# A change to a kernel

A Trainium2 kernel in raw Bass. Each change is traced through the code before it is run; then its result is given, and at the end why.

## The inputs

From the reference program:

~~~python
kernel_name = 'mk_gnn_resnorm_d4_gnn_r16_1fafc5'
~~~

The reference program's inputs, by name, type and shape:

~~~text
x: float32 [3125, 96]
src: int32 [53125]
dst: int32 [53125]
edge_attr_32: float32 [53125, 32]
L1_gnn_W1_msg: float32 [96, 96]
L1_gnn_W1_edge: float32 [32, 96]
L1_gnn_W1_root: float32 [96, 96]
L1_gnn_b1: float32 [96]
L1_gnn_W2_msg: float32 [96, 96]
L1_gnn_W2_edge: float32 [32, 96]
L1_gnn_W2_root: float32 [96, 96]
L1_gnn_b2: float32 [96]
L3_gnn_W1: float32 [96, 96]
L3_gnn_b1: float32 [96]
L3_gnn_gn_weight: float32 [96]
L3_gnn_gn_bias: float32 [96]
L3_gnn_gn_mean_scale: float32 [96]
L3_gnn_W2: float32 [96, 96]
L3_gnn_b2: float32 [96]
~~~

## The kernel

This version passes the check below. Parts that the changes do not touch are left out, as marked.

~~~python
import concourse.bass as bass
from concourse import mybir
from contextlib import ExitStack, contextmanager
F32 = mybir.dt.float32
F16 = mybir.dt.float16
BF16 = mybir.dt.bfloat16
I32 = mybir.dt.int32
ALU = mybir.AluOpType
ACT = mybir.ActivationFunctionType
X_AXIS = mybir.AxisListType.X
N, F, E = 3125, 96, 53125
P = 125
T = N // P
C = E // P
SRC_MID = N // 2
# ... lines 16 to 19 left out
W = 5
S = P // W
NW = N // W
Q = 128
# ... lines 24 to 28 left out
RB = 5
# ... lines 30 to 33 left out
STEPS_AT = 9
ATW = N + 3
BLK = 4
# ... lines 37 to 43 stand in the diff
EP = NE_T * ET
CH = 104
GT = 4
GW = GT * ET
# ... lines 48 to 53 stand in the diff
RING = 13
# ... lines 55 to 61 stand in the diff
CLEARED = 16
AE = 4 * 32
HP = 80
NPREP = 50
DEEP = 3
PREP = 32 * E // (HP * NPREP)
WHOLE = P // 16 * 16
class Chain:
    def __init__(self, eng, sem):
        self.eng, self.sem, self.n = eng, sem, 0
# ... lines 72 to 84 left out
def build(nc, x, src, dst, src_cols, ea_t, w, out):
    top = ExitStack()
    with top:
        def keep(name, shape, dt):
            return top.enter_context(nc.sbuf_tensor(name, shape, dt))
        def sem(name):
            return top.enter_context(nc.semaphore(name))
        table = keep("counts", [128, T, ATW], F16)
        at = table[0:P, :, :]
        ident = keep("ident", [128, 128], F32)
        ident16 = keep("ident16", [128, 128], F16)
# ... lines 96 to 109 left out
        xs_d = nc.dram_tensor("state_parked", (P, T, F), F32).ap()
        ctx = dict(nc=nc, sem=sem, at=at, table=table, ident=ident, ident16=ident16, dinv=dinv, dinv_lo=dinv_lo, dsqrt=dsqrt,
# ... lines 112 to 115 left out
        ctx["ea_d"] = nc.dram_tensor("attr_halves", (2, 32, E), F16).ap()
# ... lines 117 to 121 left out
        xs = rows[:, :, :].bitcast(F32)[0:P, :, :]
        build_counts(ctx, src, dst, xs, x)
        with ExitStack() as st:
            hs = hop_state(ctx, st, "l0", teleports=False)
            stored = hops(ctx, "l0", hs, xs, 1.0, 0.0, 2, norm=xs, out=xs_d, halves=AttrHalves(ctx, st, "l0a"), later=True)
        convs_at = -(-nc.sbuf_base // 32) * 32
        ctx["wide"] = nc.alloc_sbuf_tensor_at("l2_wide", [P, N], F32, offset=convs_at)
        xs2 = nc.alloc_sbuf_tensor_at("x_state_back", [P, T, F], F32, offset=convs_at + BACK_AT)
        with ExitStack() as s1:
# ... lines 131 to 136 left out
            result = ConvResult(ctx, "c1r", rows)
            with phase_semaphores(nc) as phase_sem:
                result.root = ctx["root"]
                edge_conv(ctx, "c1", y, result, head, phase_sem, ends=True)
                head.begin("c2h", "W2_edge")
                with ExitStack() as st:
                    node_product(ctx, "c2w", result.res[0:P, :, :], "W2_msg", "W2_root", "b2", y16=y, conv=result, head=head)
            result = ConvResult(ctx, "c2r", rows)
            second = ExitStack()
            result.root = ctx["wide"][:, 0:T * F].rearrange("p (t f) -> p t f", f=F)
            result.state, result.parked, result.s_state = xs2, xs_d, [sem(f"c2r_state{g}") for g in range(T // G)]
            edge_conv(ctx, "c2", y, result, head, second.enter_context(phase_semaphores(nc)))
        xs = xs2
        keep("wide_and_state", [128, BACK_AT // 4 + T * F], F32)
# ... lines 151 to 159 stand in the diff
def node_view(dram):
    return dram.rearrange("(t p) f -> p t f", p=P)
def build_counts(c, src, dst, xs, x):
    nc, at, table, ident, ident16 = c["nc"], c["at"], c["table"], c["ident"], c["ident16"]
    deg = c["deg"]
    with ExitStack() as st:
        sem = st.enter_context(phase_semaphores(nc))
        def sb(name, shape, dt=F32):
            return st.enter_context(nc.sbuf_tensor(f"b_{name}", shape, dt))
        def spare(k, cols, dt, rows=P, skip=0):
            wide = 1 if dt in (F16, BF16) else 2
# ... lines 171 to 183 left out
        pv, pvf, first = sb("pv", [P, 1], I32), sb("pvf", [P, 1]), sb("first", [P, 1])
# ... lines 185 to 203 left out
        count = spare(6, NW, F32, 1)
# ... lines 205 to 210 left out
        ring = st.enter_context(nc.psum_tensor("count_ps", [128, RB, BANK], F32))
        ps_key = st.enter_context(nc.psum_tensor("key_ps", [128, BANK], F32))
        ps_misc = st.enter_context(nc.psum_tensor("misc_ps", [128, BANK], F32))
# ... lines 214 to 241 left out
        with nc.Block() as block:
# ... lines 243 to 366 left out
            def _(pe):
# ... lines 368 to 373 left out
                for i in range(GT):
                    last = pe.transpose(ps_misc[0:ET, i * CH:(i + 1) * CH], by_tile_f[:, i, :], ident[0:CH, 0:CH])
# ... lines 376 to 388 left out
                def own(m):
                    lo, hi = m * BW * W, min((m + 1) * BW * W, N)
                    by_dst = ring[:, m % RB, 0:T * (hi - lo)].rearrange("p (d t) -> p t d", t=T)
                    for t in range(lo // P, (hi - 1) // P + 1):
                        a, b = max(lo, t * P), min(hi, (t + 1) * P)
                        last = pe.matmul(by_dst[:, t, a - lo:b - lo], ident16[0:P, :], ident16[0:P, a - t * P:b - t * P],
# ... lines 395 to 397 left out
                for t in range(T):
                    pe.wait_ge(s_hot, t + 1)
                    for s in range(S):
# ... lines 401 to 404 left out
                        last = pe.matmul(ring[:, m % RB, w * P:(w + 1) * P], low[:, t % 2, s, :], hot[:, t % 2, s, 0:P],
                                         start=(w == 0), stop=False, skip_group_check=True)
                        if w == BW - 1 or n == NW - 1:
                            last = own(m)
                        if n in marks:
                            last.then_inc(s_pe, 1)
                    if t in TURN_AT:
                        turn(TURN_AT.index(t) + 1)
                    if t == DIGIT_AT:
                        pe.wait_ge(s_digit, 1)
                        for k in range(T):
                            ks = slice(k % GN * S, (k % GN + 1) * S)
                            pe.matmul(ps_deg[0:P, k:k + 1], digit[:, k // GN, ks, :].rearrange("p n d -> p (n d)"),
                                      ones[:, 0:1], start=(k == 0), stop=False, skip_group_check=True)
                def on_window(r, t, j, n, m):
                    pe.wait_ge(s_hot2, m + 1)
                    pe.matmul(ps_key[:, 0:P], low_f[:, :], hot_f[:, :], start=True, stop=True)
                    pe.matmul(ps_deg[0:P, 0:T], digit_f[:, bass.ds((P - W) - j * W, P)], tile_f[:, bass.ds((T - 1) - t, T)],
                              start=False, stop=True, skip_group_check=True).then_inc(s_bank2, 1)
# ... lines 424 to 426 left out
                rounds_and_windows(pe, on_window)
                pe.wait_ge(s_tri, 2)
# ... lines 429 to 434 stand in the diff
                def tile_of(out, a, size):
                    ch(v.tensor_scalar(out, a, float(size // 2), 1.0 / size, ALU.subtract, ALU.mult))
# ... lines 437 to 441 left out
                v.memset(at[:, :, N:ATW], 0.0)
                v.wait_ge(s_lane, 2)
                ch(v.tensor_scalar(ident[:, :], lane[:, :], row_no[:, :], None, ALU.is_equal))
                v.tensor_copy(ident16[:, :], ident[:, :])
# ... lines 446 to 450 left out
                v.sem_inc(s_ident, 1)
                v.wait_ge(s_dst, 32)
                ch(v.tensor_copy(first[:, :], di[:, 0:1]))
                v.tensor_scalar(below, edge_dst, first[:, :], None, ALU.is_gt).then_inc(s_below, 1)
# ... lines 455 to 495 left out
                steps, done = ceiling(), 0
                for t in range(T):
# ... lines 498 to 502 left out
                    for k, one_hot, width in ((0, low, 128), (1, hot, HOT)):
                        last = v.tensor_tensor(one_hot[:, t % 2, :, :].rearrange("p s (h k) -> p s h k", k=2),
# ... lines 505 to 512 left out
                    if STEPS_AT <= t < STEPS_AT + 6:
                        if done:
                            v.wait_ge(s_ceil, done)
                        next(steps).then_inc(s_ceil, 1)
                        done += 1
                def on_window(r, t, j, n, m):
                    v.wait_ge(s_bank2, m + 1)
                    v.sem_inc(s_gate, 1)
                    v.wait_ge(s_flush, n_banks)
                    to = at[:, :, bass.ds(n * W, W)]
                    v.tensor_tensor(to, to, ps_key[0:P, 0:P].rearrange("p (d t) -> p t d", t=T), ALU.add).then_inc(s_added, 1)
# ... lines 524 to 534 left out
                ch(v.tensor_scalar(e, e, -0.5, 1.5, ALU.mult, ALU.add))
                ch(v.tensor_tensor(c["dinv"][:, :], y, e, ALU.mult))
                v.tensor_scalar(c["dinv_lo"][:, :], c["dinv"][:, :], LO, None, ALU.mult)
# ... lines 538 to 543 stand in the diff
    nc = c["nc"]
    def sb(name, shape, dt):
# ... lines 546 to 559 stand in the diff
        def sb(name, dt):
            return st.enter_context(c["nc"].sbuf_tensor(f"{tag}_{name}", [HP, DEEP, PREP], dt))
        self.zeros = st.enter_context(c["nc"].sbuf_tensor(f"{tag}_zeros", [ET, GT * F], F32))
        self.s_zeros, self.s_cleared = c["sem"](f"{tag}_zeros"), c["sem"](f"{tag}_cleared")
        self.scan_v = c["scan_d"][0:EP, :].rearrange("(g p j) f -> g p (j f)", j=GT, p=ET)
        self.raw, self.hi, self.lo = sb("raw", F32), sb("hi", F16), sb("lo", F16)
        self.s_raw, self.s_put_hi, self.s_put_lo = (
            [c["sem"](f"{tag}_{n}{k}") for k in range(DEEP)] for n in ("raw", "put_hi", "put_lo"))
        self.s_hi, self.s_lo = c["sem"](f"{tag}_hi"), c["sem"](f"{tag}_lo")
        self.from_d = c["ea_t"].rearrange("r e -> (r e)").rearrange("(p c) -> p c", p=HP)
        self.to_d = [c["ea_d"][k, :, :].rearrange("r e -> (r e)").rearrange("(p c) -> p c", p=HP) for k in range(2)]
    def sync(self, sp):
        def load(n):
            sp.dma_start(self.raw[:, n % DEEP, :], self.from_d[:, n * PREP:(n + 1) * PREP]).then_inc(self.s_raw[n % DEEP], 16)
        for n in range(DEEP):
            load(n)
        for n in range(NPREP):
            at_n = slice(n * PREP, (n + 1) * PREP)
            if n < CLEARED:
                sp.wait_ge(self.s_zeros, 1)
                sp.dma_start(self.scan_v[EP // GW - 1 - n, :, :], self.zeros[:, :]).then_inc(self.s_cleared, 16)
            sp.wait_ge(self.s_hi, n + 1)
            sp.dma_start(self.to_d[0][:, at_n], self.hi[:, n % DEEP, :]).then_inc(self.s_put_hi[n % DEEP], 16)
            sp.wait_ge(self.s_lo, n + 1)
            if n + DEEP < NPREP:
                load(n + DEEP)
            sp.dma_start(self.to_d[1][:, at_n], self.lo[:, n % DEEP, :]).then_inc(self.s_put_lo[n % DEEP], 16)
    def stored(self, sp):
        sp.wait_ge(self.s_cleared, 16 * CLEARED)
        for k in range(DEEP):
            for s in (self.s_put_hi[k], self.s_put_lo[k]):
                sp.wait_ge(s, 16 * len(range(k, NPREP, DEEP)))
# ... lines 592 to 609 left out
class RowNorm:
    def __init__(self, c, st, tag, xs, sq, n=G):
        self.c, self.xs, self.n = c, xs, n
        nc = c["nc"]
        self.sq = sq
        self.mean, self.var, self.y, self.e = (
            st.enter_context(nc.sbuf_tensor(f"{tag}_{k}", [P, n], F32)) for k in ("mean", "var", "y", "e"))
        self.s_mid, self.s_sq, self.s_var, self.s_root = (c["sem"](f"{tag}_{k}") for k in ("mid", "sq", "var", "root"))
        self.groups = 0
    def centre(self, v, ch, g, h):
        x = self.xs[:, g * self.n:(g + 1) * self.n, :]
        ch(v.tensor_tensor(x, x, h, ALU.add))
        ch(v.reduce_sum(self.mean[:, :], x, X_AXIS))
        ch(v.tensor_scalar(self.mean[:, :], self.mean[:, :], 1.0 / F, None, ALU.mult))
        v.tensor_tensor(x, x, bc(self.mean[:, :], F), ALU.subtract).then_inc(self.s_mid, 1)
    def spread(self, v, ch, g):
        v.wait_ge(self.s_sq, g + 1)
        ch(v.reduce_sum(self.var[:, :], self.sq, X_AXIS))
        v.tensor_scalar(self.var[:, :], self.var[:, :], 1.0 / F, EPS, ALU.mult, ALU.add).then_inc(self.s_var, 1)
    def scale(self, v, ch, g):
        x = self.xs[:, g * self.n:(g + 1) * self.n, :]
        v.wait_ge(self.s_root, g + 1)
        ch(v.reciprocal(self.y[:, :], self.y[:, :]))
        newton(v, ch, self.y[:, :], self.e[:, :], self.var[:, :])
        return v.tensor_tensor(x, x, bc(self.y[:, :], F), ALU.mult)
    def scalar(self, act, g):
        act.wait_ge(self.s_mid, g + 1)
        act.activation(self.sq, self.xs[:, g * self.n:(g + 1) * self.n, :], ACT.Square).then_inc(self.s_sq, 1)
        act.wait_ge(self.s_var, g + 1)
        act.activation(self.y[:, :], self.var[:, :], ACT.Sqrt).then_inc(self.s_root, 1)
class TileNorm:
    def __init__(self, c, st, tag, xs, junk):
        self.xs, self.junk = xs, junk
        nc = c["nc"]
        self.total, self.less, self.sq = (st.enter_context(nc.sbuf_tensor(f"{tag}_{k}", [P, T], F32)) for k in ("total", "less", "sq"))
        self.var, self.y, self.e = (st.enter_context(nc.sbuf_tensor(f"{tag}_{k}", [P, G], F32)) for k in ("var", "y", "e"))
        self.s_x, self.s_sum, self.s_less, self.s_sq, self.s_var, self.s_root = (
            c["sem"](f"{tag}_{k}") for k in ("x", "sum", "less", "sq", "var", "root"))
# ... lines 648 to 663 left out
    def finish(self, v, ch, g):
# ... lines 665 to 667 left out
        for k in range(G):
            t = g * G + k
            last = v.tensor_scalar(self.xs[:, t, :], self.xs[:, t, :], self.less[:, t:t + 1], self.y[:, k:k + 1], ALU.add, ALU.mult)
        return last
# ... lines 672 to 674 left out
    ch(v.tensor_scalar(e, e, -0.5, 1.5, ALU.mult, ALU.add))
    ch(v.tensor_tensor(y, y, e, ALU.mult))
def hops(c, tag, h, x0, keep, teleport, count, norm=None, bias=None, out=None, halves=None, later=False):
# ... lines 678 to 691 stand in the diff
                    one(hop, t, hop * T + t + 1, hop == count - 1)
# ... lines 693 to 699 stand in the diff
            def _(sp):
                if halves:
                    halves.sync(sp)
                if bias:
                    sp.dma_start(b_sb[:, :], row_vector(c, bias, P)).then_inc(s_b, 16)
                if out is not None:
                    for g in range(NG):
                        sp.wait_ge(s_out, g + 1)
                        for ps in (slice(0, WHOLE), slice(WHOLE, P)):
                            sp.dma_start(out[ps, g * G:(g + 1) * G, :], norm[ps, g * G:(g + 1) * G, :]).then_inc(s_stored, 16)
                    if not later:
                        sp.wait_ge(s_stored, 32 * NG)
                if halves:
                    halves.stored(sp)
# ... lines 714 to 723 stand in the diff
                        if t == 0:
# ... lines 725 to 739 stand in the diff
                    gs = slice(g * G, (g + 1) * G)
                    act.wait_ge(s_pre, g + 1)
                    act.activation(u[0][:, gs, 0:F], uf[:, gs, :], ACT.Copy, scale=1.0 / LO).then_inc(s_prehi, 1)
                if xa is not None:
# ... lines 744 to 750 stand in the diff
                    if not last_hop:
# ... lines 752 to 758 stand in the diff
                            rn.total_of(act, t - 1)
                        if t >= 2:
                            rn.squares_of(act, t - 2)
                        if t >= G + 2 and t % G == 2:
                            rn.root_of(act, t // G - 1)
                program(one)
                if rn:
                    rn.total_of(act, T - 1)
                    rn.squares_of(act, T - 2)
                    rn.squares_of(act, T - 1)
                    rn.root_of(act, NG - 1)
            @block.vector
            def _(v):
# ... lines 772 to 782 left out
                ch(v.scalar_tensor_tensor(cf[:, :], dinv[:, :], LO * keep, dinv[:, :], ALU.mult, ALU.mult))
                v.tensor_scalar(cl[:, :], cf[:, :], 1.0 / LO, None, ALU.mult).then_inc(s_cl, 1)
                v.wait_ge(s_cl, 1)
                v.wait_ge(s_prehi, NG + 1 if xa is not None else NG)
                if bias:
                    v.wait_ge(s_b, 16)
                if bias:
                    for g in range(NG):
# ... lines 791 to 801 stand in the diff
                        v.wait_ge(s_hi, n)
                        v.scalar_tensor_tensor(u[(hop + 1) % 2][:, t, F:2 * F], u[(hop + 1) % 2][:, t, 0:F], -LO,
                                               uf[:, t, :], ALU.mult, ALU.add).then_inc(s_u, 1)
                        return
                    if xa is not None:
                        v.wait_ge(s_uf, n)
                    if rn is None:
                        v.tensor_scalar(uf[:, t, :], uf[:, t, :], c["dsqrt"][:, t:t + 1], None, ALU.mult)
                        return
                    v.scalar_tensor_tensor(norm[:, t, :], uf[:, t, :], c["dsqrt"][:, t:t + 1], norm[:, t, :],
                                           ALU.mult, ALU.add).then_inc(rn.s_x, 1)
# ... lines 813 to 816 left out
                    if t >= G + 2 and t % G == 2:
                        rn.finish(v, ch, t // G - 1).then_inc(s_out, 1)
                program(one)
                if rn:
                    rn.mean_of(v, T - 1)
                    rn.var_of(v, NG - 1)
                    rn.finish(v, ch, NG - 1).then_inc(s_out, 1)
        return s_stored, 32 * NG
def node_product(c, tag, xs, w1, w2=None, bias=None, hs=None, first=None, y16=None, conv=None, parked=None, head=None):
    nc, sem, ident = c["nc"], c["sem"], c["ident"]
    graph_norm = first is not None
    m = 2 * F if w2 else F
    per = 2 if w2 else G
    turns = [range(i, min(i + BLK, T)) for i in range(0, T, BLK)]
    batches = [range(i, min(i + per, T)) for i in range(0, T, per)]
# ... lines 832 to 872 stand in the diff
                    yv = node_view(c["y_d"])
                    for a, b in zip(cuts, cuts[1:]):
                        sp.wait_ge(s_o, -(-b // per))
                        for ps in (slice(0, WHOLE), slice(WHOLE, P)):
                            sp.dma_start(yv[ps, a:b, :], y[ps, a:b, :]).then_inc(head.s_y, 16)
# ... lines 878 to 880 left out
            def _(pe):
                def turn(i):
                    if i >= 3:
                        pe.wait_ge(s_c, i - 2)
                    if conv:
                        pe.wait_ge(conv.s_ready, -(-turns[i].stop // G))
                    for t in turns[i]:
                        last = pe.transpose(pt[0:F, i % 3, (t % BLK) * P:(t % BLK + 1) * P], xs[:, t, :], ident[0:P, 0:P])
                    last.then_inc(s_t, 1)
                def first_product(i):
                    r = turns[i]
                    pe.wait_ge(s_c, i + 1)
                    if i >= 2:
# ... lines 894 to 899 stand in the diff
                        pe.wait_ge(s_w, n_w)
                    if graph_norm and i:
                        first_product(i - 1)
# ... lines 903 to 911 stand in the diff
                        pe.wait_ge(s_n, NT + (r.stop - 1) // BLK + 1)
                    else:
                        pe.wait_ge(s_c, (r.stop - 1) // BLK + 1)
                    if b >= 4:
                        pe.wait_ge(s_o, b - 3)
                    for j, t in enumerate(r):
# ... lines 918 to 923 stand in the diff
                    r = turns[i]
                    act.wait_ge(s_t, i + 1)
                    act.activation(xt[0:F, r.start * P:r.stop * P], pt[0:F, i % 3, 0:len(r) * P], ACT.Copy).then_inc(s_c, 1)
                if graph_norm:
                    def squares(i):
# ... lines 929 to 931 left out
                        act.activation(junk[0:F, :, :].rearrange("p t f -> p (t f)")[:, r.start * P:r.stop * P],
                                       xt[0:F, r.start * P:r.stop * P], ACT.Square, bias=col[:, 8:9],
                                       accum_out=part[:, NT + i:NT + i + 1]).then_inc(s_n, 1)
                    act.wait_ge(s_w, n_w)
                    for i, r in enumerate(turns):
                        act.wait_ge(s_y, i + 1)
                        act.activation(xt[0:F, r.start * P:r.stop * P], py[0:F, i % 2, 0:len(r) * P], ACT.Identity,
                                       bias=par[:, 3:4], accum_out=part[:, i:i + 1]).then_inc(s_a, 1)
# ... lines 940 to 946 left out
                    for r in turns:
                        piece = xt[0:F, r.start * P:r.stop * P]
                        act.activation(piece, piece, ACT.Relu, bias=col[:, 5:6], scale=col[:, 4:5]).then_inc(s_n, 1)
                elif not w2:
                    for i in range(NT):
                        copy(i)
                if conv:
                    conv.stored(act)
                if w2:
                    def park(a, z):
                        act.wait_ge(s_o, -(-z // per))
                        for ps in (slice(0, WHOLE), slice(WHOLE, P)):
# ... lines 959 to 965 stand in the diff
                            head.scalar(act)
                        act.wait_ge(s_y, b + 1)
                        act.activation(y[:, r.start:r.stop, 0:F], of(r, slice(0, F)), ACT.Copy, scale=YS).then_inc(s_hi, 1)
                        if b >= 2 and left[0][1] <= batches[b - 2].stop:
# ... lines 970 to 979 left out
            def _(v):
                ch = Chain(v, s_ch)
                if w2:
                    v.wait_ge(s_w, n_w)
                if graph_norm:
                    total, shift, square, middle, from_shift, more = (col[:, k:k + 1] for k in (7, 8, 1, 9, 10, 11))
                    for i, r in enumerate(turns):
                        if i == 3:
                            v.wait_ge(s_a, 1)
                            v.tensor_scalar(shift, part[:, 0:1], -1.0 / (BLK * P), None, ALU.mult).then_inc(s_m, 1)
                        v.wait_ge(s_t, i + 1)
                        v.tensor_copy(xt[0:F, r.start * P:r.stop * P], pt[0:F, i % 3, 0:len(r) * P]).then_inc(s_c, 1)
                    v.wait_ge(s_w, n_w)
                    v.wait_ge(s_a, NT)
# ... lines 994 to 1000 left out
                    v.wait_ge(s_n, NT)
                    ch(v.reduce_sum(square, part[:, NT:2 * NT], X_AXIS))
                    v.scalar_tensor_tensor(square, square, 1.0 / N, more, ALU.mult, ALU.add).then_inc(s_m, 1)
                    v.wait_ge(s_m, 3)
                    ch(v.reciprocal(col[:, 3:4], col[:, 2:3]))
# ... lines 1006 to 1016 stand in the diff
                        v.wait_ge(s_hi, b + 1)
                        v.scalar_tensor_tensor(y[:, r.start:r.stop, F:m], of(r, slice(0, F)), YS, y[:, r.start:r.stop, 0:F],
                                               ALU.mult, ALU.subtract)
                        v.tensor_tensor(root[:, r.start:r.stop, :], of(r, slice(F, m)),
                                        b_row[:, :].unsqueeze(1).to_broadcast([P, len(r), F]), ALU.add).then_inc(s_o, 1)
# ... lines 1022 to 1027 stand in the diff
            return st.enter_context(c["nc"].sbuf_tensor(f"head_{name}", shape, dt))
        TE = (IT - FROM_POOL) * ET
        self.c, self.TE = c, TE
        self.we, self.lane = sb("we", [AE, F], F16), sb("lane", [P, 1], F32)
        self.srcs, self.off = sb("srcs", [128, TE], F16), sb("offset_srcs", [P, TE], F16)
    def begin(self, tag, w_edge):
        self.w_edge = w_edge
        self.s_w, self.s_wf, self.s_we, self.s_init, self.s_srcs, self.s_off, self.s_y, self.s_root = (
            self.c["sem"](f"{tag}_{n}") for n in ("w", "wf", "we", "init", "srcs", "off", "y", "root"))
# ... lines 1037 to 1041 left out
    def offset_srcs(self, act, i):
        act.wait_ge(self.s_srcs, 16 * i + 16)
        act.activation(self.off[:, :], self.srcs[0:P, :], ACT.Identity, bias=self.lane[:, 0:1]).then_inc(self.s_off, 1)
    def sync(self, sp, wf):
        for k in range(4):
            sp.dma_start(wf[32 * k:32 * k + 32, :], self.c["w"][self.w_edge]).then_inc(self.s_w, 16)
        self.load_srcs(sp, 0, self.TE)
    def gpsimd(self, pool):
        pool.sem_inc(self.s_off, 1)
# ... lines 1051 to 1063 left out
def edge_conv(c, tag, y, result, head, sem, ends=False):
    nc, ident, ident16, ea_d = c["nc"], c["ident"], c["ident16"], c["ea_d"]
# ... lines 1066 to 1074 left out
    with ExitStack() as st:
        def sb(name, shape, dt):
            return st.enter_context(nc.sbuf_tensor(f"{tag}_{name}", shape, dt))
# ... lines 1078 to 1090 left out
        msg = st.enter_context(nc.psum_tensor(f"{tag}_msg", [128, 2, BANK], F32))
        acc = st.enter_context(nc.psum_tensor(f"{tag}_taken", [128, ACCS, BANK], F32))
        tr = st.enter_context(nc.psum_tensor(f"{tag}_tr", [128, 2, BANK], F32))
# ... lines 1094 to 1101 left out
        result.s_st = s_st
# ... lines 1103 to 1105 left out
        with nc.Block(no_gpsimd_drain=True) as block:
# ... lines 1107 to 1172 left out
            def _(pe):
                def messages(i, g):
# ... lines 1175 to 1183 left out
                    for j in range(GT):
                        t = g * GT + j
                        to = msg[0:F, k, j * ET:(j + 1) * ET]
                        row = gat[:, i % 2, t, :] if t < FROM_POOL else taken_rows(t - FROM_POOL, 1)[:, 0, :]
                        pe.matmul(to, row[:, 0:F], ident16[:, :], start=False, stop=False)
                        last = pe.matmul(to, row[:, F:2 * F], ident16[:, :], start=False, stop=(j == GT - 1))
                    last.then_inc(s_msg, 1)
                def take(i, h):
# ... lines 1192 to 1194 left out
                    def one(k, j):
# ... lines 1196 to 1199 left out
                    if 0 < h < NC - 1:
                        for k in range(len(chunk)):
                            for j in range(TAKEN):
                                last = one(k, j)
                    else:
                        for b in range(NB):
# ... lines 1206 to 1209 left out
                            for j in range(2 * b, min(2 * b + 2, TAKEN)):
                                for k in range(len(chunk)):
                                    last = one(k, j)
                            if h == NC - 1:
                                last.then_inc(s_pair, 1)
                    if h < NC - 1:
                        last.then_inc(s_took, 1)
                def turn_back(i, g):
# ... lines 1218 to 1220 left out
                    for j in range(GT):
                        last = pe.transpose(tr[0:ET, g % 2, j * F:(j + 1) * F], scanned[0:F, g % 2, j * ET:(j + 1) * ET], ident[0:F, 0:F])
                    last.then_inc(s_tr, 1)
                def takes(i, *chunks):
                    if i < N_IT:
# ... lines 1226 to 1231 stand in the diff
                    takes(i + 1, 0, 1)
                    if i:
                        turn_back(i - 1, 3)
# ... lines 1235 to 1245 left out
            def _(v):
                def one_hots(i, *chunks):
                    for h in chunks if i < N_IT else ():
# ... lines 1249 to 1255 left out
                        for k, t in enumerate(CHUNKS[h]):
                            last = v.tensor_scalar(hot[:, SLOTS[h % len(SLOTS)] + k, :], off[:, :], float(t * P - SRC_MID), None, ALU.is_equal)
# ... lines 1258 to 1337 left out
class ConvResult:
    def __init__(self, c, tag, rows):
        self.c, self.rows, self.res, self.root, self.state = c, rows, rows[:, :, :].bitcast(F32), None, None
        self.s_maxima = [c["sem"](f"{tag}_maxima{g}") for g in range(T // G)]
        self.s_root = [c["sem"](f"{tag}_root{g}") for g in range(T // G)]
        self.s_ready = c["sem"](f"{tag}_ready")
# ... lines 1344 to 1347 left out
    def stored(self, eng):
        for s in self.s_st:
            eng.wait_ge(s, 16 * 2 * N_IT + 16)
    def gpsimd(self, pool):
        self.stored(pool)
        for t in range(EARLY, T):
            self.gather(pool, t)
    def load_state(self, sp, g):
# ... lines 1356 to 1365 stand in the diff
    def vector(self, v, ch, g):
        res, root = (a[0:P, g * G:(g + 1) * G, :] for a in (self.res, self.root))
        v.wait_ge(self.s_root[g], 32)
        v.wait_ge(self.s_maxima[g], 16 * G)
# ... lines 1370 to 1384 stand in the diff
        with nc.Block() as block:
            @block.gpsimd
            def _(pool):
                pool.sem_inc(s_w, HB)
# ... lines 1389 to 1397 stand in the diff
                    return pe.matmul(ps[:, t % HB, 0:2 * F], at[:, k, t * P:t * P + 128], u[hop % 2][:, k, :],
                                     start=(k == 0), stop=(k == T - 1), skip_group_check=True)
# ... lines 1400 to 1405 stand in the diff
                                pe.wait_ge(s_w, hop * T + t + 1)
                            for k in range(g * G, g * G + G):
                                last = product(hop, t, k)
                            if g == NG - 1:
                                last.then_inc(s_pe, 1)
                    for t in range(by_group, T):
                        pe.wait_ge(s_w, hop * T + t + 1)
                        for k in range(T):
                            if t == 0:
                                pe.wait_ge(s_u, hop * T + k + 1)
                            last = product(hop, t, k)
                        last.then_inc(s_pe, 1)
            @block.scalar
            def _(act):
                def high(g, n):
                    act.wait_ge(s_pre, n)
                    act.activation(u[0][:, group(g), 0:F], uf[:, group(g), :], ACT.Copy, scale=1.0 / LO).then_inc(s_prehi, 1)
                conv.stored(act)
                for g in range(NG):
                    rn.scalar(act, g)
                    if g:
                        high(g - 1, g)
                high(NG - 1, NG)
                act.activation(xa, uf[:, :, :], ACT.Copy, scale=teleport).then_inc(s_xa, 1)
                act.wait_ge(s_cl, 2)
                for hop in range(count + 1):
                    for t in range(T):
                        n = hop * T + t + 1
                        b = t % HB
                        act.wait_ge(s_pe, n)
                        act.wait_ge(s_w, n)
                        act.activation(clo[:, b, :], ps[0:P, b, F:2 * F], ACT.Copy,
                                       scale=(cl if hop < count else cl_next)[:, t:t + 1]).then_inc(s_clo, 1)
                        if hop < count - 1:
                            act.wait_ge(s_uf, n)
                            act.activation(u[(hop + 1) % 2][:, t, 0:F], uf[:, t, :], ACT.Copy, scale=1.0 / LO).then_inc(s_hi, 1)
                        elif hop == count - 1:
# ... lines 1443 to 1457 left out
            def _(v):
                ch = Chain(v, s_ch)
                dinv = c["dinv"]
                def scaled(g):
                    v.tensor_tensor(uf[:, group(g), :], norm[:, group(g), :], bc(c["dinv_lo"][:, group(g)], F), ALU.mult).then_inc(s_pre, 1)
# ... lines 1463 to 1466 left out
                for g in range(NG + 1):
                    if g < NG:
                        conv.vector(v, ch, g)
                    if g == 0:
                        conv.stored(v)
                        for to, low_to, by in ((cf, cl, keep), (cf_next, cl_next, 1.0)):
                            ch(v.scalar_tensor_tensor(to[:, :], dinv[:, :], LO * by, dinv[:, :], ALU.mult, ALU.mult))
                            v.tensor_scalar(low_to[:, :], to[:, :], 1.0 / LO, None, ALU.mult).then_inc(s_cl, 1)
                    if g:
                        rn.spread(v, ch, g - 1)
                    if g < NG:
                        v.wait_ge(conv.s_state[g], 32)
                        rn.centre(v, ch, g, conv.res[0:P, group(g), :])
                    if g:
                        ch(rn.scale(v, ch, g - 1))
# ... lines 1482 to 1484 left out
                low(NG - 1, NG)
                v.wait_ge(s_cl, 2)
                for hop in range(count + 1):
                    for t in range(T):
                        n = hop * T + t + 1
                        b = t % HB
                        v.wait_ge(s_clo, n)
                        v.scalar_tensor_tensor(uf[:, t, :], ps[0:P, b, 0:F], (cf if hop < count else cf_next)[:, t:t + 1],
                                               clo[:, b, :], ALU.mult, ALU.add).then_inc(s_w, 1)
                        v.wait_ge(s_w, n + HB)
                        if hop == count:
# ... lines 1496 to 1498 left out
                        if hop < count - 1:
                            v.wait_ge(s_hi, n)
                            v.scalar_tensor_tensor(u[(hop + 1) % 2][:, t, F:2 * F], u[(hop + 1) % 2][:, t, 0:F], -LO,
# ... lines 1502 to 1546 left out
~~~

## The check

Each version is built for the chip and then run in the instruction-level simulator with its race detector on. The run must end, and the outputs must be finite and agree with the reference within bounds. A version can fail by a data race, a semaphore race, a deadlock, NaN or inf, wrong values, a read of memory that it has not written, or a refusal by the build. The simulator fills memory that was never written with NaN and refuses most reads of bytes that still belong to an earlier tile.

## Change 1, to the kernel above

~~~diff
--- before.py
+++ after.py
@@ -37,7 +37,8 @@
 BANK = 512
 G = 5
 GE = G * P
-HB = 5
+HB = 7
+HB_FIRST = 5
 EPS = 1e-5
 ET = 128
 NE_T = 416
@@ -48,6 +49,7 @@
 IT = 16
 N_IT = NE_T // IT
 FROM_POOL = 11
+RESULTS_BEFORE = {0: (0, 1), 2: (2,), 4: (3,), 7: (4,)}
 CHUNKS = tuple(range(3 * h, 3 * h + 3) for h in range(7)) + (range(21, 25),)
 NC = len(CHUNKS)
 SLOTS = (0, 3, 6, 9)
@@ -55,7 +57,7 @@
 ACCS = 4
 AHEAD = 3
 EARLY = 2 * FROM_POOL
-STATES_EARLY = 2
+STATES_EARLY = 1
 BACK_AT = -(-4 * N // 32) * 32
 CUTS = (0, 6, 12, 18, 22, T)
 N_STORED = 32 * (len(CUTS) - 1)
@@ -151,9 +153,10 @@
         with ExitStack() as st:
             hs = hop_state(ctx, st, "l2")
             h = hs["uf"]
-            sixteen_and_one(ctx, "l2", hs, result, xs, 0.9, 0.1, 16)
+            last = LastWeights(ctx, st, "g2l", "g_W2", "g_W1", "g_b1")
+            sixteen_and_one(ctx, "l2", hs, result, xs, 0.9, 0.1, 16, last)
             second.close()
-            node_product(ctx, "g2w", h, "g_W2", hs=hs, first="g_W1", bias="g_b1")
+            node_product(ctx, "g2w", h, "g_W2", hs=hs, first=last)
             hops(ctx, "g2", hs, h, 1.0, 0.0, 1, bias="g_b2", norm=xs, out=node_view(out))
 def bc(ap, n):
     return ap.unsqueeze(2).to_broadcast([ap.shape[0], ap.shape[1], n])
@@ -429,6 +432,7 @@
                 pe.wait_ge(s_idx_out, 1)
                 pe.matmul(ps_misc[0:P, 0:T], tri[:, :], deg[:, :], start=True, stop=False)
                 pe.matmul(ps_misc[0:P, 0:T], tri[0:1, :], start_f[:, :], start=False, stop=True).then_inc(s_end, 1)
+                stay_warm(pe, ps_key, ident16, 12)
             @block.vector
             def _(v):
                 ch = Chain(v, s_ch)
@@ -538,6 +542,9 @@
                 v.scalar_tensor_tensor(c["dsqrt"][:, :], loops, 1.0 / LO, c["dinv"][:, :], ALU.mult, ALU.mult)
                 v.wait_ge(s_end, 1)
                 v.tensor_scalar(c["ends"][:, 0, :], ps_misc[0:P, 0:T], 1.0, 0.0, ALU.subtract, ALU.max)
+def stay_warm(pe, bank, ident16, n):
+    for _ in range(n):
+        pe.matmul(bank[:, 0:128], ident16[:, :], ident16[:, :], start=True, stop=True, skip_group_check=True)
 def row_vector(c, name, n):
     return c["w"][name].rearrange("(o f) -> o f", o=1).to_broadcast([n, F])
 def hop_state(c, st, tag, teleports=True):
@@ -546,14 +553,14 @@
         return st.enter_context(nc.sbuf_tensor(f"{tag}_{name}", shape, dt))
     u1 = c["conv_rows"] if teleports else sb("u1", [P, T, 2 * F], F16)
     h = dict(u=[c["rows16"][0:P, :, :], u1[0:P, :, :]], uf=sb("uf", [P, T, F], F32),
-             cf=sb("cf", [P, T], F32), cl=sb("cl", [P, T], F32))
+             cf=sb("cf", [P, T], F32), cl=sb("cl", [P, T], F32), banks=HB if teleports else HB_FIRST)
     if teleports:
         wide = c["wide"]
         h.update(cf_next=sb("cf_next", [P, T], F32), cl_next=sb("cl_next", [P, T], F32),
                  wide=wide, xa=wide[:, 0:T * F].rearrange("p (t f) -> p t f", f=F),
                  clo=wide[:, T * F:(T + HB) * F].rearrange("p (b f) -> p b f", f=F))
     else:
-        h.update(clo=sb("clo", [P, HB, F], F32))
+        h.update(clo=sb("clo", [P, HB_FIRST, F], F32))
     return h
 class AttrHalves:
     def __init__(self, c, st, tag):
@@ -678,14 +685,15 @@
     nc, sem, at = c["nc"], c["sem"], c["at"]
     u, uf, clo, cf, cl = (h[n] for n in ("u", "uf", "clo", "cf", "cl"))
     xa = h["xa"] if teleport else None
-    NG = T // G
+    NG, banks = T // G, h["banks"]
     with ExitStack() as st:
-        ps = st.enter_context(nc.psum_tensor(f"{tag}_ps", [128, HB, BANK], F32))
+        ps = st.enter_context(nc.psum_tensor(f"{tag}_ps", [128, banks, BANK], F32))
+        idle = st.enter_context(nc.psum_tensor(f"{tag}_idle", [128, BANK], F32))
         s_ch, s_pre, s_prehi, s_cl, s_b = (sem(f"{tag}_{n}") for n in ("ch", "pre", "prehi", "cl", "b"))
         s_pe, s_clo, s_w, s_uf, s_hi, s_u = (sem(f"{tag}_{n}") for n in ("pe", "clo", "w", "uf", "hi", "u"))
         s_out, s_stored = sem(f"{tag}_out"), sem(f"{tag}_stored")
         rn = TileNorm(c, st, f"{tag}_n", norm, u[count % 2][:, :, :].bitcast(F32)) if norm is not None else None
-        b_sb = st.enter_context(nc.sbuf_tensor(f"{tag}_bias", [P, F], F32)) if bias else None
+        b_sb = h["wide"][:, 0:F] if bias else None
         def program(one):
             for hop in range(count):
                 for t in range(T):
@@ -693,7 +701,7 @@
         with nc.Block() as block:
             @block.gpsimd
             def _(pool):
-                pool.sem_inc(s_w, HB)
+                pool.sem_inc(s_w, banks)
                 if halves:
                     halves.gpsimd(pool)
             @block.sync
@@ -714,10 +722,10 @@
             @block.tensor
             def _(pe):
                 def product(hop, t, k):
-                    return pe.matmul(ps[:, t % HB, 0:2 * F], at[:, k, t * P:t * P + 128], u[hop % 2][:, k, :],
+                    return pe.matmul(ps[:, t % banks, 0:2 * F], at[:, k, t * P:t * P + 128], u[hop % 2][:, k, :],
                                      start=(k == 0), stop=(k == T - 1), skip_group_check=True)
                 def one(hop, t, n, last_hop):
-                    if n <= HB:
+                    if n <= banks:
                         return
                     pe.wait_ge(s_w, n)
                     for k in range(T):
@@ -725,15 +733,18 @@
                             pe.wait_ge(s_u, n + k)
                         last = product(hop, t, k)
                     last.then_inc(s_pe, 1)
-                pe.wait_ge(s_w, HB)
+                stay_warm(pe, idle, c["ident16"], 20)
+                pe.wait_ge(s_w, banks)
                 for g in range(NG):
                     pe.wait_ge(s_u, g * G + G)
-                    for t in range(HB):
+                    for t in range(banks):
                         for k in range(g * G, g * G + G):
                             last = product(0, t, k)
                         if g == NG - 1:
                             last.then_inc(s_pe, 1)
                 program(one)
+                if halves:
+                    stay_warm(pe, idle, c["ident16"], 125)
             @block.scalar
             def _(act):
                 for g in range(NG):
@@ -744,7 +755,7 @@
                     act.activation(xa, uf[:, :, :], ACT.Copy, scale=teleport).then_inc(s_prehi, 1)
                 act.wait_ge(s_cl, 1)
                 def one(hop, t, n, last_hop):
-                    b = t % HB
+                    b = t % banks
                     act.wait_ge(s_pe, n)
                     act.wait_ge(s_w, n)
                     act.activation(clo[:, b, :], ps[0:P, b, F:2 * F], ACT.Copy, scale=cl[:, t:t + 1]).then_inc(s_clo, 1)
@@ -752,7 +763,7 @@
                         if xa is not None:
                             act.wait_ge(s_uf, n)
                         else:
-                            act.wait_ge(s_w, n + HB)
+                            act.wait_ge(s_w, n + banks)
                         act.activation(u[(hop + 1) % 2][:, t, 0:F], uf[:, t, :], ACT.Copy, scale=1.0 / LO).then_inc(s_hi, 1)
                     elif rn:
                         if t >= 1:
@@ -791,11 +802,11 @@
                         gs = slice(g * G, (g + 1) * G)
                         ch(v.tensor_tensor(norm[:, gs, :], norm[:, gs, :], b_sb[:, :].unsqueeze(1).to_broadcast([P, G, F]), ALU.add))
                 def one(hop, t, n, last_hop):
-                    b = t % HB
+                    b = t % banks
                     v.wait_ge(s_clo, n)
                     v.scalar_tensor_tensor(uf[:, t, :], ps[0:P, b, 0:F], cf[:, t:t + 1], clo[:, b, :],
                                            ALU.mult, ALU.add).then_inc(s_w, 1)
-                    v.wait_ge(s_w, n + HB)
+                    v.wait_ge(s_w, n + banks)
                     if xa is not None:
                         v.tensor_tensor(uf[:, t, :], uf[:, t, :], xa[:, t, :], ALU.add).then_inc(s_uf, 1)
                     if not last_hop:
@@ -832,41 +843,40 @@
     with ExitStack() as st:
         def sb(name, shape, dt=F32):
             return st.enter_context(nc.sbuf_tensor(f"{tag}_{name}", shape, dt))
-        wc = sb("w", [F, m])
+        wc = first.wc if first else sb("w", [F, m])
         xt = sb("xt", [F, N]) if w2 else hs["wide"][0:F, :]
         y = y16 if w2 else hs["uf"]
         b_row = sb("b_row", [P, F]) if w2 else None
         wf = sb("edge_w", [AE, F]) if head else None
         root = c["root"] if w2 else None
-        wa = sb("wa", [F, F]) if graph_norm else None
-        par = sb("par", [F, 4]) if graph_norm else None
+        wa = first.wa if first else None
+        par = first.par if first else None
         part = sb("part", [F, 2 * len(turns)]) if graph_norm else None
         col = sb("col", [F, 12]) if graph_norm else None
         junk = hs["u"][0] if graph_norm else None
         pt = st.enter_context(nc.psum_tensor(f"{tag}_pt", [128, 3, BANK], F32))
         py = st.enter_context(nc.psum_tensor(f"{tag}_py", [128, 4, BANK], F32))
+        idle = st.enter_context(nc.psum_tensor(f"{tag}_idle", [128, BANK], F32))
         s_w, s_t, s_c, s_y, s_hi, s_o, s_ch, s_n, s_m, s_a = (
             sem(f"{tag}_{n}") for n in ("w", "t", "c", "y", "hi", "o", "ch", "n", "m", "a"))
-        n_w = 16 * (1 + 2 * bool(w2) + 5 * graph_norm)
+        s_w = first.s_w if first else s_w
+        n_w = 16 * (6 if first else 3)
         NT = len(turns)
         def of(r, width):
             b = r.start // per
             return py[0:P, b % 4, 0:len(r) * m].rearrange("p (t f) -> p t f", f=m)[:, :, width]
-        def groups_before(b):
-            return -(-min(T, (-(-batches[b].stop // BLK) + 1) * BLK) // G)
+        def needed_by(i, b):
+            return batches[b].stop + per > i * BLK
         cuts = CUTS
         with nc.Block() as block:
             @block.sync
             def _(sp):
                 if conv:
+                    for g in range(T // G):
+                        conv.load_root(sp, g)
                     conv.stored(sp)
-                sp.dma_start(wc[0:F, 0:F], c["w"][w1]).then_inc(s_w, 16)
-                if graph_norm:
-                    with nc.allow_non_contiguous_dma(reason="vectors of F values, one to a partition"):
-                        for i, name in enumerate(("gn_weight", "gn_bias", "gn_scale", bias)):
-                            sp.dma_start(par[:, i:i + 1], c["w"][name].rearrange("(f o) -> f o", o=1)).then_inc(s_w, 16)
-                    sp.dma_start(wa[:, :], c["w"][first]).then_inc(s_w, 16)
                 if w2:
+                    sp.dma_start(wc[0:F, 0:F], c["w"][w1]).then_inc(s_w, 16)
                     sp.dma_start(wc[0:F, F:m], c["w"][w2]).then_inc(s_w, 16)
                     sp.dma_start(b_row[:, :], row_vector(c, bias, P)).then_inc(s_w, 16)
                     head.sync(sp, wf)
@@ -894,6 +904,8 @@
                         pe.wait_ge(s_a, i - 1)
                     pe.matmul(py[0:F, i % 2, 0:len(r) * P], wa[:, :], xt[:, r.start * P:r.stop * P],
                               start=True, stop=True).then_inc(s_y, 1)
+                if conv:
+                    stay_warm(pe, idle, c["ident16"], 120)
                 for i in range(NT if graph_norm else 2):
                     turn(i)
                     if graph_norm and i == 0:
@@ -903,9 +915,11 @@
                 if graph_norm:
                     first_product(NT - 1)
                 pe.wait_ge(s_w, n_w)
+                if graph_norm:
+                    stay_warm(pe, idle, c["ident16"], 110)
                 done = NT if graph_norm else 2
                 for b, r in enumerate(batches):
-                    while done < NT and r.stop > (done - 1) * BLK:
+                    while done < NT and needed_by(done, b):
                         turn(done)
                         done += 1
                     if graph_norm:
@@ -918,6 +932,7 @@
                         last = pe.matmul(py[0:P, b % 4, j * m:(j + 1) * m], xt[:, t * P:(t + 1) * P], wc[:, :],
                                          start=True, stop=True)
                     last.then_inc(s_y, 1)
+                stay_warm(pe, idle, c["ident16"], 16)
             @block.scalar
             def _(act):
                 def copy(i):
@@ -959,7 +974,7 @@
                             act.dma_start(c["root_d"][ps, a:z, :], root[ps, a:z, :]).then_inc(head.s_root, 16)
                     done, left = 0, list(zip(cuts, cuts[1:]))
                     for b, r in enumerate(batches):
-                        while done < NT and r.stop + 2 * per > done * BLK:
+                        while done < NT and needed_by(done, b):
                             copy(done)
                             done += 1
                         if b == 3:
@@ -1006,11 +1021,9 @@
                     newton(v, ch, col[:, 3:4], col[:, 6:7], col[:, 1:2])
                     ch(v.tensor_tensor(col[:, 4:5], col[:, 3:4], par[:, 0:1], ALU.mult))
                     v.scalar_tensor_tensor(col[:, 5:6], col[:, 0:1], col[:, 4:5], par[:, 1:2], ALU.mult, ALU.add).then_inc(s_m, 1)
-                group = 0
                 for b, r in enumerate(batches):
-                    while conv and group < groups_before(b):
+                    for group in RESULTS_BEFORE.get(b, ()) if conv else ():
                         conv.vector(v, ch, group)
-                        group += 1
                     if head and b == 3:
                         head.vector(v, wf)
                     if w2:
@@ -1022,6 +1035,19 @@
                     else:
                         v.wait_ge(s_y, NT + b + 1)
                         v.tensor_copy(y[:, r.start:r.stop, :], of(r, slice(0, F))).then_inc(s_o, 1)
+class LastWeights:
+    def __init__(self, c, st, tag, w, first, bias):
+        def sb(name, shape):
+            return st.enter_context(c["nc"].sbuf_tensor(f"{tag}_{name}", shape, F32))
+        self.c, self.names, self.vectors = c, (w, first), ("gn_weight", "gn_bias", "gn_scale", bias)
+        self.wc, self.wa, self.par = sb("w", [F, F]), sb("wa", [F, F]), sb("par", [F, 4])
+        self.s_w = c["sem"](f"{tag}_w")
+    def sync(self, sp):
+        for to, name in zip((self.wc, self.wa), self.names):
+            sp.dma_start(to[:, :], self.c["w"][name]).then_inc(self.s_w, 16)
+        with self.c["nc"].allow_non_contiguous_dma(reason="vectors of F values, one to a partition"):
+            for i, name in enumerate(self.vectors):
+                sp.dma_start(self.par[:, i:i + 1], self.c["w"][name].rearrange("(f o) -> f o", o=1)).then_inc(self.s_w, 16)
 class ConvHead:
     def __init__(self, c, st):
         def sb(name, shape, dt):
@@ -1226,6 +1252,7 @@
                         for h in chunks:
                             take(i, h)
                 pe.wait_ge(head.s_we, 2)
+                stay_warm(pe, tr[:, 0, :], ident16, 12)
                 takes(0, *range(NC))
                 for i in range(N_IT):
                     messages(i, 0)
@@ -1356,10 +1383,9 @@
         for ps in (slice(0, WHOLE), slice(WHOLE, P)):
             sp.dma_start(self.state[ps, g * G:(g + 1) * G, :], self.parked[ps, g * G:(g + 1) * G, :]).then_inc(self.s_state[g], 16)
     def early(self, sp):
-        for g in range(T // G):
+        for g in range(STATES_EARLY if self.state is not None else 0):
             self.load_root(sp, g)
-            if self.state is not None and g < STATES_EARLY:
-                self.load_state(sp, g)
+            self.load_state(sp, g)
     def load_root(self, sp, g):
         for ps in (slice(0, WHOLE), slice(WHOLE, P)):
             sp.dma_start(self.root[ps, g * G:(g + 1) * G, :], self.c["root_d"][ps, g * G:(g + 1) * G, :]).then_inc(self.s_root[g], 16)
@@ -1370,15 +1396,16 @@
         ch(v.tensor_tensor(root, root, res, ALU.add))
         ch(v.scalar_tensor_tensor(res, root, 0.01, root, ALU.mult, ALU.max))
         v.sem_inc(self.s_ready, 1)
-def sixteen_and_one(c, tag, h, conv, norm, keep, teleport, count):
+def sixteen_and_one(c, tag, h, conv, norm, keep, teleport, count, last):
     nc, sem, at = c["nc"], c["sem"], c["at"]
     u, uf, xa, clo, cf, cl, cf_next, cl_next = (h[n] for n in ("u", "uf", "xa", "clo", "cf", "cl", "cf_next", "cl_next"))
     NG = T // G
     with ExitStack() as st:
         ps = st.enter_context(nc.psum_tensor(f"{tag}_ps", [128, HB, BANK], F32))
+        idle = st.enter_context(nc.psum_tensor(f"{tag}_idle", [128, BANK], F32))
         s_ch, s_pre, s_prehi, s_cl, s_xa = (sem(f"{tag}_{n}") for n in ("ch", "pre", "prehi", "cl", "xa"))
         s_pe, s_clo, s_w, s_uf, s_hi, s_u, s_next = (sem(f"{tag}_{n}") for n in ("pe", "clo", "w", "uf", "hi", "u", "next"))
-        rn = RowNorm(c, st, f"{tag}_r", norm, clo)
+        rn = RowNorm(c, st, f"{tag}_r", norm, clo[:, 0:G, :])
         tn = TileNorm(c, st, f"{tag}_n", norm, xa)
         def group(g):
             return slice(g * G, (g + 1) * G)
@@ -1389,9 +1416,12 @@
                 conv.gpsimd(pool)
             @block.sync
             def _(sp):
-                conv.stored(sp)
                 for g in range(STATES_EARLY, NG):
+                    conv.load_root(sp, g)
+                    if g == STATES_EARLY:
+                        conv.stored(sp)
                     conv.load_state(sp, g)
+                last.sync(sp)
             @block.tensor
             def _(pe):
                 def product(hop, t, k):
@@ -1400,6 +1430,8 @@
                 for hop in range(count + 1):
                     by_group = HB if hop in (0, count) else 0
                     for g in range(NG if by_group else 0):
+                        if hop == 0:
+                            stay_warm(pe, idle, c["ident16"], 25 if g else 340)
                         pe.wait_ge(s_u, hop * T + g * G + G)
                         for t in range(HB):
                             if g == 0:
~~~

### Trace

1. Hunks in order.
- `HB` 5→7, `HB_FIRST = 5`: PSUM slot counts.
- `RESULTS_BEFORE`: order of `conv.vector` calls in `node_product`.
- `STATES_EARLY` 2→1: which state groups load inside `edge_conv`.
- `LastWeights`: tiles `wc`, `wa`, `par` and semaphore `s_w`, loaded a block earlier.
- `stay_warm`: dummy matmuls into `ps_key`, `idle` banks and `tr`.
- `hop_state`: `banks`, a larger `clo`.
- `hops`: `HB`→`banks`, `b_sb` moved into `wide`.
- `node_product`: `load_root` on sync, `needed_by`, weights removed.
- `early`: roots only with states.
- `sixteen_and_one`: 7 banks plus `idle`, `sq` slice, root loads, `last.sync`.

2. PSUM space. `hops` "l0" takes 5+1 banks, "g2" 7+1, `sixteen_and_one` 7+1, `node_product` 3+4+1. The total is at most 8 of the 8 banks the Trainium skill gives in its PSUM page. It fits.

3. Is `clo` inside `wide`? `wide[:, T * F:(T + HB) * F]` spans columns 2400 to 3072 of 3125. `RowNorm` gets `clo[:, 0:G, :]`, five rows as `n=G` expects. In range.

4. `b_sb = h["wide"][:, 0:F]` is only evaluated with a bias, so "l0" (which has no `wide`) skips it. For "g2", teleport is 0.0, so `xa` is None and columns 0 to 96 are otherwise unused; `clo` starts at 2400. The DMA raises `s_b`, and vector has `v.wait_ge(s_b, 16)` before reading. Closed.

5. `LastWeights`: two weights plus four vectors is 6 DMAs, 96 in all, and `n_w = 16 * 6`. Act, vector and PE all have `wait_ge(s_w, n_w)`. The name `self.s_w` replaces the local one. Closed.

6. `stay_warm` operands: `ident16[:, :]` is written on all 128 rows by `v.tensor_copy(ident16[:, :], ident[:, :])`. Output is 128 fp32 columns, one bank. The `idle` banks have no reader; `tr[:, 0, :]` is written before any `turn_back`. For `ps_key`, the last reader is vector's `tensor_tensor(to, to, ps_key...)`; PE has passed `s_tri` and `s_idx_out` waits, but the lines giving their increments are left out, so nothing is decided there.

7. `node_product` with conv: can the new order deadlock? `needed_by(i, b)` is `batches[b].stop + 2 > 4i`. PE starts with turns 0 and 1 (ready 1 and 2; vector gives 2 before batch 0). Turn 2 comes at b=3 (10>8), needing ready 3, given at vector's b=2. Turn 3 comes at b=5, ready 4, given at b=4. Turn 5 comes at b=9 (22>20), ready 5, given at b=7. Act copies 1 at b=1 (6>4), before batch 2 reads tiles 4 and 5. No cycle.

8. `load_root` on sync reads `root_d` while act's `park` writes it in the same block. Cut 0 to 6 is parked after `s_o` 3, and vector did groups 0 and 1, each behind `v.wait_ge(self.s_root[g], 32)`. Cut 6 to 12 follows batch 5, with group 2 done before batch 2; cut 12 to 18 follows batch 8, with group 3 done before batch 4; cut 18 to 22 follows group 4 at batch 7. Loads precede overwrites.

9. Roots of c2: `early` loads group 0 of both root and state; the sync loop in `sixteen_and_one` loads groups 1 to 4 of both. Each `s_root[g]` and `s_state[g]` gets 32. Counts agree.

10. `hops` with `banks`: "l0" has count 2 and 5 banks, and 25 is a multiple of 5, so the slot of item n is (n-1)%5 across hops. "g2" has 7 banks but count 1, so no wrap occurs between hops. For t=7, n=8: PE waits `s_w` 8 = 7 initial + 1 item, and bank 0 was item 1. Closed.

11. `sixteen_and_one` with HB=7 and 17 hops. The slot is `t % HB`, restarted each hop, while the free count is `hop * T + t + 1` with `pool.sem_inc(s_w, HB)` in front. Is item n's bank released by item n-7? Within hop 0, yes: t=21 (n=22) uses bank 0 and waits for item 15 (t=14). Across hops, 25 % 7 = 4, so the slots do not line up.

12. First trip of hop 1: n=26, t=0, bank 0. `pe.wait_ge(s_w, 26)` is met with 7+19, items 1 to 19 consumed. Bank 0's previous item is t=21, n=22. With HB=5 the same wait gave 21 items and bank 0's last item was t=20, n=21, exactly enough. Does another wait cover it? `pe.wait_ge(s_u, hop * T + k + 1)` for k=0 asks only 26, i.e. the new `u` row 0, which vector makes after item 1. The `start=True` matmul with k=0 thus may overwrite bank 0 while act (`ps[0:P, b, F:2 * F]`) or vector (`ps[0:P, b, 0:F]`) has yet to read item 22. Only k=21 waits for row 21. Later tiles of this hop are safe, since k=24 waited for 50. `clo` is also safe in this hop, because `s_pe` 26 follows that wait.

13. Last hop, 16: `by_group` is 7 and group g=0 writes seven banks after `s_u` 405 only. t=0 waits `s_w` 401: items to 394, while bank 0 held n=397. t=1: 395 against 398. t=2: 396 against 399. t=3 waits 404: items to 397, while bank 3 held n=400, the item PE has only just finished. t=4: bank 4 held n=394, with 398 assured, so safe. For t=3 only fifteen short matmuls stand between the end of item 400 and the overwrite, roughly the time act and vector need to read it. The PSUM page warns that such an overlap of TensorE with another engine in one bank and quadrant is an error, not an arbitrated stall.

14. Does anything outside these waits order it? The printed PE loop has no wait on `s_clo` or `s_uf`, and the bank expressions in `product`, act and vector all remain `t % HB`. The counter stays consistent with itself, so there is no hang; the reads simply lack an edge to the next write.

15. Weighing: the missing order between PE's bank-0 write at hop 1 and the reads of item 22, repeated at every later hop and widened to banks 0 to 3 in the last, is a race by structure. Overwritten partial sums would give wrong values only as a consequence. The forecast is a data race in PSUM in the 16-hop phase; the remaining doubt is whether the detector credits a wait with increments past its threshold.

Verdict before the run: it fails with a data race (chance of passing: 10 in 100).

### Result

The version failed with a data race.

~~~text
PsumBankConflict: PSUM bank conflict (core 0): PE WRITE(l2_ps) and the earlier Activation READ(l2_ps) both use PSUM bank 0, partitions 0-31, and nothing orders them: the earlier instruction is Activation instruction #1058 and engine PE is only synchronized with Activation instructions through #1052.
Prior Instruction I-37192 : ACT Activation wait:S[l2_w]>=22 out=[dt.float32@l2_wide_4858_set+2400:[[3125, 125], [1, 96]]] in=[dt.float32@l2_ps_set+96:[[3584, 125], [1, 96]], 0, dt.float32@l2_cl_set+21:[[25, 125], [1, 1]], 0] func=ActivationFunctionType.Copy  update:S[l2_clo]++1
Current Instruction I-26271 :  PE Matmult wait:S[l2_u]>=26 out=[dt.float32@l2_ps_set:[[3584, 128], [1, 192]]] in=[dt.float16@conv_rows_set:[[4800, 125], [1, 192]], dt.float16@counts_set:[[78200, 125], [1, 128]]] start_tensor_calc=True stop_tensor_calc=False tile_size=(128, 128) tile_position=(0, 0) 
~~~

## Trying a fix

Step 12 found this. The Activation read behind `l2_w` >= 22, with `cl` column 21, is item 22 (t=21) in bank 0; the PE write behind `l2_u` >= 26 is hop 1's t=0, k=0. The slots should follow the running item number, as the `s_w` count does.

~~~diff
--- before.py
+++ after.py
@@ -1426,5 +1426,5 @@
             def _(pe):
                 def product(hop, t, k):
-                    return pe.matmul(ps[:, t % HB, 0:2 * F], at[:, k, t * P:t * P + 128], u[hop % 2][:, k, :],
+                    return pe.matmul(ps[:, (hop * T + t) % HB, 0:2 * F], at[:, k, t * P:t * P + 128], u[hop % 2][:, k, :],
                                      start=(k == 0), stop=(k == T - 1), skip_group_check=True)
                 for hop in range(count + 1):
@@ -1464,5 +1464,5 @@
                     for t in range(T):
                         n = hop * T + t + 1
-                        b = t % HB
+                        b = (n - 1) % HB
                         act.wait_ge(s_pe, n)
                         act.wait_ge(s_w, n)
@@ -1520,5 +1520,5 @@
                     for t in range(T):
                         n = hop * T + t + 1
-                        b = t % HB
+                        b = (n - 1) % HB
                         v.wait_ge(s_clo, n)
                         v.scalar_tensor_tensor(uf[:, t, :], ps[0:P, b, 0:F], (cf if hop < count else cf_next)[:, t:t + 1],
~~~

Item n now takes slot (n-1) % 7 in `ps` and `clo`, last held by item n-7, which the existing `s_w` wait for n proves consumed. The last hop's grouped start waits only up to 407, for item 400, already issued, so no cycle appears. Bank totals and counts stay the same. `hops` has 5 banks over two hops of 25, or one hop, so it needs no edit. Left-out uses of the slot and later phases remain the doubt. Chance of passing: 88 in 100.

The patched version passed the check.

The run confirms that one running slot number in `product` and in the Scalar and Vector loops lets all 17 hops pass; no hunk was tested alone and the patched version was not run on a chip. It cures the fault: it adds no wait and gives up nothing of the change, which keeps its seven banks. The doubt about left-out uses of the slot did not show in the check.

## Why change 1 failed

The deciding rule comes from the code: PE may refill a PSUM slot when `s_w`, preloaded with `HB`, shows that the item `HB` earlier was consumed. By that count alone, this holds only if the slot was last used by that item or an earlier one. Before the change, a hop of 25 items was a whole number of rounds of five slots, so the restart at each hop did no harm.

A run on the chip could go wrong too: the Trainium skill's PSUM page says that overlapping accesses by two engines to one bank and quadrant raise an error, and colliding reads mostly return wrong data.

The trace in hindsight. Steps 11 and 12 decided it and hold. The recount of step 13 agrees: for hop 16 the waits assure items to 394, 395, 396 and 397, against 397, 398, 399 and 400 in the banks.

Step 13's "roughly the time act and vector need" was a guess. Its last-hop overlap was never reported by a run, since the check stopped at hop 1; the renumbering in the patched version orders it too. Step 6 left the `ps_key` order open on left-out lines; the patched version keeps that code and passes, so the checker accepts it. The doubt in step 15 about the detector is settled for the reported pair.

To carry over. When a change alters the number of slots in a ring, check that the item which the free count proves consumed is the one that last held the slot, above all where the index restarts each pass and the pass length is not a multiple of the new slot count.
